# A change to a kernel

A Trainium2 kernel in Tile for eight cores. Each change is traced through the code before it is run; then its result is given, and at the end why.

## The inputs

From the reference program:

~~~python
kernel_name = 'mk_hybrid_d1_jaxref_r8_d49a73'
~~~

The reference program's inputs, by name, type and shape, before any split over the cores:

~~~text
L0_attn_a_x: bfloat16 [1, 1024, 256]
L0_attn_a_Wq: bfloat16 [256, 256]
L0_attn_a_bq: bfloat16 [256]
L0_attn_a_Bq: bfloat16 [16, 256]
L0_attn_a_Aq: bfloat16 [256, 16]
L0_attn_a_Wk: bfloat16 [256, 256]
L0_attn_a_bk: bfloat16 [256]
L0_attn_a_Bk: bfloat16 [16, 256]
L0_attn_a_Ak: bfloat16 [256, 16]
L0_attn_a_Wv: bfloat16 [256, 256]
L0_attn_a_bv: bfloat16 [256]
L0_attn_a_Bv: bfloat16 [16, 256]
L0_attn_a_Av: bfloat16 [256, 16]
L0_attn_a_Wo: bfloat16 [256, 256]
L0_attn_a_bo: bfloat16 [256]
L0_attn_a_Bo: bfloat16 [16, 256]
L0_attn_a_Ao: bfloat16 [256, 16]
L0_attn_b_Wqkv: bfloat16 [256, 16, 48]
L0_attn_b_bqkv: bfloat16 [16, 48]
L0_attn_b_Wout: bfloat16 [16, 16, 256]
L0_attn_b_bout: bfloat16 [256]
L0_ffn_w1: bfloat16 [1024, 256]
L0_ffn_b1: bfloat16 [1024]
L0_ffn_w2: bfloat16 [256, 1024]
L0_ffn_b2: bfloat16 [256]
~~~

## The kernel

This version passes the check below.

~~~python
from concourse import mybir
import concourse.bass as bass
from concourse.masks import make_identity
F32 = mybir.dt.float32
BF = mybir.dt.bfloat16
H16 = mybir.dt.float16
AF = mybir.ActivationFunctionType
ALU = mybir.AluOpType
AX = mybir.AxisListType
ET = mybir.EngineType
ALL = [list(range(8))]
C8 = ("core_a", "core_b", "hbm")
EXPSET = "natural_log_exp_and_others"
def input_shard_spec():
    spec = {f"L0_attn_a_W{n}": (C8, None) for n in "qkv"}
    spec |= {f"L0_attn_a_A{n}": (C8, None) for n in "qkv"}
    spec |= {f"L0_attn_a_b{n}": (C8,) for n in "qkv"}
    spec["L0_ffn_w1"] = (C8, None)
    spec["L0_ffn_w2"] = (None, C8)
    return spec
def kernel(tc, ins, outs):
    with tc.sbuf_pool(name="sb", bufs=1) as sb, tc.sbuf_pool(name="wk", bufs=2) as wk, tc.psum_pool(name="ps", bufs=1) as ps:
        body(tc, ins, outs, sb, wk, ps)
def body(tc, ins, outs, sb, wk, ps):
    nc = tc.nc
    out = outs[0]
    x = ins["L0_attn_a_x"][0]
    a = lambda k: ins["L0_attn_a_" + k]
    b = lambda k: ins["L0_attn_b_" + k]
    f = lambda k: ins["L0_ffn_" + k]
    S_ = lambda shape, dt=F32, nm="S": ps.tile(shape, dt, tag="S", bufs=2, name=nm)
    U_ = lambda shape, dt=F32, nm="U": ps.tile(shape, dt, tag="U", bufs=3, name=nm)
    V_ = lambda shape, dt=F32, nm="V": ps.tile(shape, dt, tag="V", bufs=1, name=nm)
    PE, ACT, DVE, POOL = nc.tensor, nc.scalar, nc.vector, nc.gpsimd
    xs = [sb.tile([128, 4, 256], BF, name=f"x{c}") for c in range(2)]
    astk = sb.tile([96, 48], BF, name="astk")
    wstk = sb.tile([96, 256], BF, name="wstk")
    bstk = sb.tile([48, 256], BF, name="bstk")
    bqk = sb.tile([128, 2], BF, name="bqk")
    bv1 = sb.tile([128, 32], BF, name="bv1")
    w1s = sb.tile([128, 256], BF, name="w1s")
    w2s = sb.tile([128, 2, 128], BF, name="w2s")
    wof = sb.tile([128, 2, 256], BF, name="wof")
    bof = sb.tile([16, 256], BF, name="bof")
    aos = sb.tile([128, 2, 16], BF, name="aos")
    b1r = sb.tile([128, 128], BF, name="b1r")
    br = sb.tile([128, 256], BF, name="br")
    bvr = sb.tile([16, 16], BF, name="bvr")
    wv = sb.tile([128, 2, 16, 16], BF, name="wv")
    wout = sb.tile([128, 2, 256], BF, name="wout")
    xo = sb.tile([128, 256], BF, name="xo")
    idb = sb.tile([128, 128], BF, name="idb")
    xv = x.rearrange("(p n) d -> p n d", n=8)
    sem = {k: tc.alloc_semaphore("ld_" + k) for k in ("w", "a", "b", "x0", "x1", "f", "o", "m")}
    sched = tc.manual_schedule(engines={ET.PE, ET.Activation, ET.DVE, ET.Pool})
    with sched:
        DVE.memset(astk[:], 0.0)
        DVE.memset(b1r[:], 0.0)
        DVE.memset(br[:], 0.0)
        DVE.memset(bqk[:], 0.0)
        for r in (32, 96):
            DVE.memset(bqk[r : r + 1, 1:2], 1.0)
        with tc.tile_critical(name="loads", done={
            (sem["w"], 96): [wstk, bstk], (sem["a"], 48): [astk], (sem["b"], 80): [bqk, bv1],
            (sem["x0"], 16): [xs[0]], (sem["x1"], 16): [xs[1]],
            (sem["f"], 32): [w1s, w2s], (sem["o"], 48): [wof, bof, aos],
            (sem["m"], 16 * 8): [b1r, br, bvr, wv, wout],
        }):
            sy = nc.sync
            def ldx(c):
                sy.dma_start(out=xs[c][:], in_=xv[:, 4 * c : 4 * c + 4, :]).then_inc(sem[f"x{c}"], 16)
            for i, n in enumerate("qkv"):
                POOL.dma_start(out=astk[32 * i : 32 * i + 32, 16 * i : 16 * i + 16], in_=a("A" + n)[:, :]).then_inc(sem["a"], 16)
            ldx(0)
            for i, n in enumerate("qkv"):
                sy.dma_start(out=wstk[32 * i : 32 * i + 32, :], in_=a("W" + n)[:, :]).then_inc(sem["w"], 16)
            ldx(1)
            for i, n in enumerate("qkv"):
                sy.dma_start(out=bstk[16 * i : 16 * i + 16, :], in_=a("B" + n)[:, :]).then_inc(sem["w"], 16)
            for i, v in enumerate((a("bq"), a("bk"))):
                for h in range(2):
                    sy.dma_start(out=bqk[64 * h : 64 * h + 16, i : i + 1], in_=v[16 * h : 16 * h + 16].unsqueeze(1)).then_inc(sem["b"], 16)
            sy.dma_start(out=bv1[:], in_=a("bv")[:].unsqueeze(0).broadcast_to([128, 32])).then_inc(sem["b"], 16)
            sy.dma_start(out=w1s[:], in_=f("w1")[:, :]).then_inc(sem["f"], 16)
            sy.dma_start(out=w2s[:], in_=f("w2").rearrange("(m p) f -> p m f", p=128)).then_inc(sem["f"], 16)
            sy.dma_start(out=wof[:], in_=a("Wo").rearrange("(m p) f -> p m f", p=128)).then_inc(sem["o"], 16)
            sy.dma_start(out=bof[:], in_=a("Bo")[:, :]).then_inc(sem["o"], 16)
            sy.dma_start(out=aos[:], in_=a("Ao").rearrange("(m p) f -> p m f", p=128)).then_inc(sem["o"], 16)
            for m in range(2):
                sy.dma_start(out=wv[:, m], in_=b("Wqkv")[128 * m : 128 * m + 128, :, 32:48]).then_inc(sem["m"], 16)
            sy.dma_start(out=wout[:], in_=b("Wout").rearrange("(m h) d o -> (h d) m o", m=2)).then_inc(sem["m"], 16)
            sy.dma_start(out=b1r[0:8, :], in_=f("b1")[:].rearrange("(r f) -> r f", r=8)).then_inc(sem["m"], 16)
            for i, v in enumerate((a("bo"), f("b2"), b("bout"))):
                sy.dma_start(out=br[i : i + 1, :], in_=v[:].unsqueeze(0)).then_inc(sem["m"], 16)
            sy.dma_start(out=bvr[:], in_=b("bqkv")[:, 32:48]).then_inc(sem["m"], 16)
        make_identity(nc, idb[:])
        ACT.preload_act_table_set(EXPSET)
        warm = sb.tile([128, 512], H16, name="warm")
        DVE.memset(warm[:], 0.0)
        wt = sb.tile([128, 2, 6, 64], H16, name="wt")
        DVE.memset(wt[:], 0.0)
        mxb = sb.tile([128, 8, 128], H16, name="mxb")
        DVE.memset(mxb[:], 0.0)
        va = sb.tile([128, 8, 34], H16, name="va")
        for col in (0, 33):
            DVE.memset(va[:, :, col : col + 1], 1.0)
        def busy(k, bank=U_):
            dm = bank([128, 512], F32, "dm")
            for _ in range(k):
                PE.matmul(dm[:], warm[:, 0:128], warm[:], start=True, stop=True)
        busy(8)
        epsb = sb.tile([128, 1], F32, name="epsb")
        DVE.memset(epsb[:], 1e-5)
        neg1 = sb.tile([128, 2, 1], F32, name="neg1")
        DVE.memset(neg1[:], -1.0)
        ones = sb.tile([128, 128], H16, name="ones")
        DVE.memset(ones[:], 1.0)
        cneg = sb.tile([128, 128], H16, name="cneg")
        DVE.memset(cneg[:], -1.0 / 256.0)
        onesf = sb.tile([128, 128], F32, name="onesf")
        DVE.memset(onesf[:], 1.0 / 262144.0)
        idh = sb.tile([128, 128], H16, name="idh")
        ACT.copy(idh[:], idb[:])
        idf = sb.tile([128, 128], F32, name="idf")
        ids = sb.tile([96, 96], BF, name="ids")
        ACT.copy(ids[:], idb[0:96, 0:96])
        ACT.mul(ids[0:32, :], idb[0:32, 0:96], 0.25)
        v0 = V_([128, 512], F32, "v0")
        at_ps, wt_ps, cm_ps = v0[0:48, 0:96], v0[:, 96:288].rearrange("p (m c) -> p m c", m=2), v0[:, 288:384]
        at = sb.tile([48, 96], H16, name="at")
        wtr = sb.tile([128, 2, 96], H16, name="wtr")
        def wt1():
            PE.matmul(at_ps, astk[:], ids[:], start=True, stop=True)
            ACT.mul(at[:], at_ps, 0.5)
        def wt2():
            for m in range(2):
                PE.matmul(wt_ps[:, m], wstk[:, 128 * m : 128 * m + 128], ids[:], start=True, stop=False)
                PE.matmul(wt_ps[:, m], bstk[:, 128 * m : 128 * m + 128], at[:], start=False, stop=True)
            ACT.copy(wtr[:], wt_ps)
        def wt3():
            for m in range(2):
                PE.matmul(cm_ps, cneg[:], wtr[:, m, :], start=(m == 0), stop=(m == 1))
            g6 = lambda ap: ap.rearrange("p m (g k) -> p m g k", k=16)
            DVE.tensor_tensor(wt[:, :, :, 0:16], g6(wtr[:]), g6(cm_ps.unsqueeze(1).broadcast_to([128, 2, 96])), ALU.add)
            POOL.tensor_scalar(bqf[:, 0:1], bqk[:, 0:1], 0.25, None, ALU.mult)
            POOL.tensor_copy(bqf[:, 1:2], bqk[:, 1:2])
        bqf = sb.tile([128, 2], F32, name="bqf")
        xT = sb.tile([128, 2, 8, 128], H16, name="xT")
        dg = sb.tile([128, 8, 128], H16, name="dg")
        QT = sb.tile([128, 8, 128], H16, name="QT")
        KT = sb.tile([128, 8, 128], H16, name="KT")
        QaT = sb.tile([128, 8, 128], H16, name="QaT")
        mv = sb.tile([128, 8, 2], F32, name="mv")
        rs = sb.tile([128, 8], F32, name="rs")
        lnv = sb.tile([128, 8], F32, name="lnv")
        def stats(c):
            sts = [wk.tile([128, 6], F32, name="st", tag="st", bufs=4) for _ in range(2)]
            for j in range(2):
                n = 2 * c + j
                DVE.bn_stats(sts[j][:], xs[n // 4][:, n % 4, :])
            for j in range(2):
                DVE.bn_aggr(mv[:, 2 * c + j, :], sts[j][:])
        def rstd(h):
            sl = slice(4 * h, 4 * h + 4)
            ACT.activation(lnv[:, sl], mv[:, sl, 1], AF.Ln, bias=epsb[:])
            ACT.activation(rs[:, sl], lnv[:, sl], AF.Exp, scale=-0.5)
        def diag(n, act):
            if act:
                ACT.activation(dg[:, n, :], idh[:], AF.Copy, scale=rs[:, n : n + 1])
            else:
                DVE.tensor_scalar(dg[:, n, :], idh[:], rs[:, n : n + 1], None, ALU.mult)
        def xTp(c):
            xp = U_([128, 2, 2, 128], F32, "xp")
            for j in range(2):
                n = 2 * c + j
                for m in range(2):
                    PE.matmul(xp[:, m, j], xs[n // 4][:, n % 4, 128 * m : 128 * m + 128], dg[:, n, :], start=True, stop=True)
            return xp
        def xTe(c, xp):
            ACT.copy(xT[:, :, 2 * c : 2 * c + 2], xp[:])
        def proj(bank, i, lo, hi):
            pr = bank([128, hi - lo, 128], F32, "pr")
            for m in range(2):
                PE.matmul(pr[:], wt[:, m, 2 * i : 2 * i + 2], xT[:, m, lo:hi], start=(m == 0), stop=(m == 1))
            return pr
        def proje(pr, i, lo, hi, act):
            dst = (QT, KT)[i][:, lo:hi]
            if act:
                ACT.activation(dst, pr[:], AF.Identity, bias=bqf[:, i : i + 1])
            else:
                DVE.tensor_scalar(dst, pr[:], bqf[:, i : i + 1], None, ALU.add)
        def vproj():
            v_ps = V_([128, 8, 32], F32, "v_ps")
            for n in range(8):
                for m in range(2):
                    PE.matmul(v_ps[:, n], xT[:, m, n], wt[:, m, 4:6, 0:16], start=(m == 0), stop=(m == 1))
            vt = sb.tile([128, 8, 32], F32, name="vt")
            ACT.copy(vt[:], v_ps[:])
            POOL.tensor_add(va[:, :, 1:33], vt[:], bv1[:].unsqueeze(1).broadcast_to([128, 8, 32]))
        stats(0)
        stats(1)
        wt1()
        rstd(0)
        diag(0, True)
        diag(1, True)
        wt2()
        busy(2)
        x0 = xTp(0)
        stats(2)
        stats(3)
        diag(2, False)
        diag(3, False)
        wt3()
        x1 = xTp(1)
        busy(2, V_)
        rstd(1)
        xTe(0, x0)
        xTe(1, x1)
        for n in range(4, 8):
            diag(n, False)
        k0 = proj(S_, 1, 0, 4)
        x2 = xTp(2)
        proje(k0, 1, 0, 4, False)
        xTe(2, x2)
        x3 = xTp(3)
        k1 = proj(U_, 1, 4, 6)
        xTe(3, x3)
        q0 = proj(S_, 0, 0, 2)
        k2 = proj(U_, 1, 6, 8)
        proje(k1, 1, 4, 6, True)
        proje(q0, 0, 0, 2, False)
        proje(k2, 1, 6, 8, True)
        pid = nc.scalar.partition_id()
        nc.scalar.dma_start(out=xo[:], in_=xv[:, bass.ds(pid, 1), :].rearrange("p o d -> p (o d)"))
        obuf = sb.tile([128, 8, 34], F32, name="obuf")
        on = sb.tile([128, 8, 2, 16], H16, name="on")
        pts = {}
        hd = lambda h: slice(64 * h, 64 * h + 64)
        def S(n, h):
            s = S_([128, 1024], F32, "s")
            for c in range(2):
                PE.matmul(s[:, 512 * c : 512 * c + 512], QT[hd(h), n, :], KT[hd(h), 4 * c : 4 * c + 4, :], start=True, stop=True)
                yield
            DVE.tensor_reduce(mxb[:, n, 64 * h + 32 : 64 * h + 33], s[:], AX.X, ALU.max, negate=True)
            yield
        def tr(n):
            bank = U_([128, 512], F32, "qa")
            PE.matmul(bank[:], warm[:, 0:128], warm[:], start=True, stop=True)
            qa = bank[:, 0:128]
            PE.matmul(qa, idh[:], QT[:, n, :], start=True, stop=False)
            PE.matmul(qa, mxb[:, n, :], idh[:], start=False, stop=True)
            ACT.copy(QaT[:, n, :], qa)
        def ST(n, u):
            h, c = UNITS[u]
            s2 = U_([128, 4, 128], F32, "s2")
            for k in range(4):
                PE.matmul(s2[:, k, :], KT[hd(h), 4 * c + k, :], QaT[hd(h), n, :], start=True, stop=True)
            pts[n, u] = s2
        UNITS = ((1, 0), (1, 1), (0, 0), (0, 1))
        def both(*gens):
            for _ in zip(*gens):
                pass
        def EX(n, u):
            pt = wk.tile([128, 4, 128], H16, name="pt", tag="pt", bufs=10)
            ACT.activation(pt[:], pts[n, u][:], AF.Exp)
            pts[n, u] = pt
        def O_(n):
            return v1[:, n % 2, 0:34]
        def PV(n, us):
            for u in us:
                h, c = UNITS[u]
                for k in range(4):
                    PE.matmul(O_(n)[:, 17 * h : 17 * h + 17], pts[n, u][:, k, :], va[:, 4 * c + k, 17 * h : 17 * h + 17], start=(u == 0 and k == 0), stop=(u == 3 and k == 3))
        def fin(n):
            r = wk.tile([128, 2, 1], F32, name="r", tag="r")
            if n < 6:
                ACT.copy(obuf[:, n], O_(n))
                POOL.tensor_tensor(r[:], obuf[:, n, 0:34:33].unsqueeze(2), neg1[:], ALU.pow)
                POOL.tensor_mul(on[:, n], obuf[:, n, 1:33].rearrange("p (h d) -> p h d", h=2), r[:].broadcast_to([128, 2, 16]))
            else:
                DVE.reciprocal(r[:], O_(n)[:, 0:34:33].unsqueeze(2))
                DVE.tensor_mul(on[:, n], O_(n)[:, 1:33].rearrange("p (h d) -> p h d", h=2), r[:].broadcast_to([128, 2, 16]))
        ssum = sb.tile([128, 2], F32, name="ssum")
        ssall = sb.tile([128, 8, 2], F32, name="ssall")
        wom = sb.tile([128, 2, 256], H16, name="wom")
        tern = sb.tile([128, 2, 256], BF, name="tern")
        wmine = sb.tile([128, 2, 256], BF, name="wmine")
        wall = sb.tile([128, 8, 512], BF, name="wall")
        so = sb.tile([16, 256], H16, name="so")
        mB = sb.tile([128, 2, 256], H16, name="mB")
        bvT = sb.tile([16, 128], H16, name="bvT")
        def w_sums():
            for i, w in ((0, w1s[:]), (1, w2s[:].rearrange("p a b -> p (a b)"))):
                junk = wk.tile([128, 256], BF, name="junk", tag="junk")
                ACT.activation(junk[:], w, AF.Abs, accum_out=ssum[:, i : i + 1])
            with tc.collective(replica_groups=ALL, shared_outs=[ssall[:]], sems=1) as cc:
                (recv,) = cc.sems
                cc.remote_dma_broadcast_einops(ssall[:], ssum[:], remote_sem=recv, repeat="R p f -> S p R f")
                cc.wait_inc(recv, 16, acquire=[ssall[:]])
        aoT = sb.tile([16, 256], BF, name="aoT")
        def w_wo1():
            ao_ps = U_([16, 2, 128], F32, "ao_ps")
            for m in range(2):
                PE.matmul(ao_ps[:, m], aos[:, m, :], idb[:], start=True, stop=True)
            ACT.mul(aoT[:], ao_ps[:].rearrange("p a b -> p (a b)"), 0.5)
        def w_wo2():
            wo_ps = U_([128, 2, 256], F32, "wo_ps")
            for i in range(2):
                PE.matmul(wo_ps[:, i, :], bof[:, 128 * i : 128 * i + 128], aoT[:], start=(i == 0), stop=False)
            for i in range(2):
                for m in range(2):
                    PE.matmul(wo_ps[:, i, 128 * m : 128 * m + 128], wof[:, m, 128 * i : 128 * i + 128], idb[:], start=False, stop=(i == 1 and m == 1))
            return wo_ps
        def w_tern1():
            t_ps = U_([128, 16], F32, "t_ps")
            PE.matmul(t_ps[:], onesf[:], ssall[:].rearrange("p r t -> p (r t)"), start=True, stop=True)
            t8 = sb.tile([128, 8, 2], F32, name="t8")
            ACT.copy(t8[:].rearrange("p r t -> p (r t)"), t_ps[:])
            t4 = sb.tile([128, 4, 2], F32, name="t4")
            POOL.tensor_add(t4[:], t8[:, 0:4], t8[:, 4:8])
            t2 = sb.tile([128, 2, 2], F32, name="t2")
            POOL.tensor_add(t2[:], t4[:, 0:2], t4[:, 2:4])
            t1 = sb.tile([128, 2], F32, name="t1")
            POOL.tensor_add(t1[:], t2[:, 0], t2[:, 1])
            th = sb.tile([128, 2], F32, name="th")
            POOL.tensor_scalar(th[:], t1[:], 1e-8, 0.5, ALU.max, ALU.mult)
            nth = sb.tile([128, 2], F32, name="nth")
            POOL.tensor_scalar(nth[:], th[:], -1.0, None, ALU.mult)
            for i, w in ((0, w1s[:]), (1, w2s[:].rearrange("p a b -> p (a b)"))):
                g1 = wk.tile([128, 256], BF, name="g1", tag="g1")
                POOL.tensor_scalar(g1[:], w, th[:, i : i + 1], None, ALU.is_gt)
                g2 = wk.tile([128, 256], BF, name="g2", tag="g2")
                POOL.tensor_scalar(g2[:], w, nth[:, i : i + 1], None, ALU.is_lt)
                POOL.tensor_tensor(tern[:, i, :], g1[:], g2[:], ALU.subtract)
        def w_tern2():
            tp = U_([128, 2, 256], F32, "tp")
            for i in range(2):
                for m in range(2):
                    PE.matmul(tp[:, i, 128 * m : 128 * m + 128], tern[:, i, 128 * m : 128 * m + 128], idb[:], start=True, stop=True)
            ACT.copy(wmine[:], tp[:])
            with tc.collective(replica_groups=ALL, shared_outs=[wall[:]], sems=1) as cc:
                (recv,) = cc.sems
                cc.remote_dma_broadcast_einops(wall[:], wmine[:].rearrange("p a b -> p (a b)"), remote_sem=recv, repeat="R p f -> S p R f")
                cc.wait_inc(recv, 16, acquire=[wall[:]])
        sv = sb.tile([128, 2, 16], H16, name="sv")
        sel = sb.tile([128, 16], BF, name="sel")
        def w_sel():
            l4 = sb.tile([128, 4, 16], BF, name="l4")
            l2 = sb.tile([128, 2, 16], BF, name="l2")
            i8 = idb[:].rearrange("p (h d) -> p h d", d=16)
            POOL.tensor_add(l4[:], i8[:, 0:4], i8[:, 4:8])
            POOL.tensor_add(l2[:], l4[:, 0:2], l4[:, 2:4])
            POOL.tensor_add(sel[:], l2[:, 0], l2[:, 1])
            POOL.tensor_copy(idf[:], idb[:])
        def w_b1():
            s8 = sb.tile([128, 2, 8, 16], F32, name="s8")
            s4 = sb.tile([128, 2, 4, 16], F32, name="s4")
            s2_ = sb.tile([128, 2, 2, 16], F32, name="s2_")
            POOL.tensor_add(s8[:], wv[:, :, 0:8], wv[:, :, 8:16])
            POOL.tensor_add(s4[:], s8[:, :, 0:4], s8[:, :, 4:8])
            POOL.tensor_add(s2_[:], s4[:, :, 0:2], s4[:, :, 2:4])
            POOL.tensor_add(sv[:], s2_[:, :, 0], s2_[:, :, 1])
        svT = sb.tile([16, 384], H16, name="svT")
        def w_b2():
            so_ps = U_([16, 256], F32, "so_ps")
            for m in range(2):
                PE.matmul(so_ps[:], sel[:], wout[:, m, :], start=(m == 0), stop=(m == 1))
            ACT.copy(so[:], so_ps[:])
        def w_b3():
            bb = U_([16, 512], F32, "bb")
            for m in range(2):
                PE.matmul(bb[:, 128 * m : 128 * m + 128], sv[:, m], idh[:], start=True, stop=True)
            PE.matmul(bb[:, 256:384], bvr[:], ones[0:16, :], start=True, stop=True)
            ACT.copy(svT[:], bb[:, 0:384])
        def w_b4():
            m_ps = S_([128, 2, 256], F32, "m_ps")
            for m in range(2):
                PE.matmul(m_ps[:, m], svT[:, 128 * m : 128 * m + 128], so[:], start=True, stop=True)
            ACT.copy(mB[:], m_ps[:])
        def open_X(i):
            X = S_([128, 256], F32, "X")
            PE.matmul(X[:], idh[:, i : i + 1].broadcast_to([128, 128]), br[:], start=True, stop=False)
            return X
        def open_h():
            hp = [U_([128, 4, 128], F32, "hp") for _ in range(2)]
            for c in range(2):
                PE.matmul(hp[c][:], b1r[:], idh[:, 4 * c : 4 * c + 4].unsqueeze(2).broadcast_to([128, 4, 128]), start=True, stop=False)
            return hp
        both(S(0, 0), S(0, 1))
        q1 = proj(U_, 0, 2, 6)
        proje(q1, 0, 2, 6, True)
        vproj()
        q2 = proj(U_, 0, 6, 8)
        proje(q2, 0, 6, 8, True)
        v1 = V_([128, 4, 128], F32, "v1")
        w_sel()
        w_sums()
        w_wo1()
        busy(2)
        w_b1()
        both(S(1, 0))
        wo_ps = w_wo2()
        w_b2()
        both(S(1, 1))
        tr(0)
        ACT.copy(wom[:], wo_ps[:])
        nothing = lambda: iter(range(3))
        for n in range(8):
            for u in range(4):
                if u % 2 == 0:
                    s = S(n + 2, u // 2) if n < 6 else nothing()
                next(s)
                ST(n, u)
                EX(n, u)
                if u % 2 == 1:
                    next(s)
                if u == 1:
                    if n >= 1:
                        PV(n - 1, range(4))
                        fin(n - 1)
                    if n < 7:
                        tr(n + 1)
                    if n == 1:
                        w_tern1()
                    if n == 4:
                        w_tern2()
        busy(2)
        PV(7, range(4))
        fin(7)
        w_b3()
        hp = open_h()
        w_b4()
        X = open_X(0)
        PE.matmul(X[:], idb[:], xo[:], start=False, stop=False)
        busy(3, V_)
        OR = sb.tile([128, 8, 32], H16, name="OR")
        with tc.collective(replica_groups=ALL, shared_outs=[OR[:]], sems=1) as cc:
            (recv,) = cc.sems
            cc.remote_dma_broadcast_einops(OR[:], on[:].rearrange("p n h d -> p n (h d)"), remote_sem=recv, rearrange="R p S f -> S p R f")
            cc.wait_inc(recv, 16, acquire=[OR[:]])
        tpo = V_([128, 2, 128], H16, "tpo")
        ORf = OR[:].rearrange("p r c -> p (r c)")
        for m in range(2):
            PE.transpose(tpo[:, m], ORf[:, 128 * m : 128 * m + 128], idh[:])
        orT = sb.tile([128, 2, 128], H16, name="orT")
        DVE.tensor_copy(orT[:], tpo[:])
        for m in range(2):
            PE.matmul(X[:], orT[:, m], wom[:, m], start=False, stop=(m == 1))
        def norm_T(X, i, opened=lambda Y: None, normed=lambda: None):
            Y = open_X(i)
            opened(Y)
            busy(2, V_)
            st = wk.tile([128, 6], F32, name="st2", tag="st2")
            DVE.bn_stats(st[:], X[:])
            m_ = wk.tile([128, 2], F32, name="mv2", tag="mv2")
            DVE.bn_aggr(m_[:], st[:])
            xf = wk.tile([128, 256], F32, name="xf", tag="xf")
            DVE.tensor_copy(xf[:], X[:])
            lv = wk.tile([128, 1], F32, name="lv", tag="lv")
            ACT.activation(lv[:], m_[:, 1:2], AF.Ln, bias=epsb[:])
            rr = wk.tile([128, 1], F32, name="rr", tag="rr")
            ACT.activation(rr[:], lv[:], AF.Exp, scale=-0.5)
            normed()
            PE.matmul(Y[:], idf[:], xf[:], start=False, stop=False)
            xn = wk.tile([128, 256], H16, name="xn", tag="xn")
            xt = wk.tile([128, 2, 128], H16, name="xt", tag="xt")
            tps = [V_([128, 128], H16, "tp0"), U_([128, 128], H16, "tp1")]
            for m in range(2):
                sl = slice(128 * m, 128 * m + 128)
                DVE.tensor_scalar(xn[:, sl], xf[:, sl], m_[:, 0:1], rr[:], ALU.subtract, ALU.mult)
                PE.transpose(tps[m][:], xn[:, sl], idh[:])
            for m in range(2):
                DVE.tensor_copy(xt[:, m], tps[m][:])
            return xt, Y
        def ffn(X, hp):
            xt, Y = norm_T(X, 1, normed=lambda: ACT.preload_act_table(AF.Gelu))
            g = wk.tile([128, 8, 128], H16, name="g", tag="g")
            for c in range(2):
                for m in range(2):
                    for k in range(4):
                        PE.matmul(hp[c][:, k, :], wall[:, 4 * c + k, 128 * m : 128 * m + 128], xt[:, m, :], start=False, stop=(m == 1 and k == 3))
            for c, p, q in ((0, 0, 2), (0, 2, 4), (1, 0, 2), (1, 2, 4)):
                ACT.activation(g[:, 4 * c + p : 4 * c + q, :], hp[c][:, p:q], AF.Gelu)
            for ft in range(8):
                PE.matmul(Y[:], g[:, ft, :], wall[:, ft, 256:512], start=False, stop=(ft == 7))
            return Y
        X = ffn(X, hp)
        ACT.preload_act_table_set(EXPSET)
        xt, Y = norm_T(X, 2, lambda Y: PE.matmul(Y[:], svT[:, 256:384], so[:], start=False, stop=False))
        for m in range(2):
            PE.matmul(Y[:], xt[:, m, :], mB[:, m, :], start=False, stop=(m == 1))
        hp = open_h()
        X = ffn(Y, hp)
        x4 = sb.tile([128, 256], BF, name="x4")
        DVE.tensor_copy(x4[:], X[:])
        every = sb.tile([128, 8, 256], BF, name="every")
        with tc.collective(replica_groups=ALL, shared_outs=[every[:]], sems=1) as cc:
            (recv,) = cc.sems
            cc.remote_dma_broadcast_einops(every[:], x4[:], remote_sem=recv, repeat="R p f -> S p R f")
            cc.wait_inc(recv, 16, acquire=[every[:]])
        nc.sync.dma_start(out=out[0].rearrange("(p n) d -> p n d", n=8), in_=every[:])
~~~

## The check

Each version is built for the chip and then run in the instruction-level simulator with its race detector on. The run must end, and the outputs must be finite and agree with the reference within bounds. A version can fail by a data race, a semaphore race, a deadlock, NaN or inf, wrong values, a read of memory that it has not written, or a refusal by the build. The simulator fills memory that was never written with NaN and refuses most reads of bytes that still belong to an earlier tile. Tile gives a tile its slot at its first write; tiles of one tag take their slots in the order in which the code first writes them, while other ready work may be reordered; a deadlock over slots is found when the kernel is built.

## Change 1, to the kernel above

~~~diff
--- before.py
+++ after.py
@@ -218,11 +218,11 @@
         xTe(1, x1)
         for n in range(4, 8):
             diag(n, False)
+        x2 = xTp(2)
+        x3 = xTp(3)
         k0 = proj(S_, 1, 0, 4)
-        x2 = xTp(2)
         proje(k0, 1, 0, 4, False)
         xTe(2, x2)
-        x3 = xTp(3)
         k1 = proj(U_, 1, 4, 6)
         xTe(3, x3)
         q0 = proj(S_, 0, 0, 2)
@@ -244,9 +244,8 @@
             DVE.tensor_reduce(mxb[:, n, 64 * h + 32 : 64 * h + 33], s[:], AX.X, ALU.max, negate=True)
             yield
         def tr(n):
-            bank = U_([128, 512], F32, "qa")
-            PE.matmul(bank[:], warm[:, 0:128], warm[:], start=True, stop=True)
-            qa = bank[:, 0:128]
+            bank = U_([128, 128], F32, "qa")
+            qa = bank[:]
             PE.matmul(qa, idh[:], QT[:, n, :], start=True, stop=False)
             PE.matmul(qa, mxb[:, n, :], idh[:], start=False, stop=True)
             ACT.copy(QaT[:, n, :], qa)
@@ -289,10 +288,16 @@
         so = sb.tile([16, 256], H16, name="so")
         mB = sb.tile([128, 2, 256], H16, name="mB")
         bvT = sb.tile([16, 128], H16, name="bvT")
+        wabs = sb.tile([128, 2, 256], BF, name="wabs")
+        def w_abs():
+            for i, w in ((0, w1s[:]), (1, w2s[:].rearrange("p a b -> p (a b)"))):
+                POOL.tensor_scalar(wabs[:, i, :], w, 0.0, None, ALU.abs_max)
         def w_sums():
-            for i, w in ((0, w1s[:]), (1, w2s[:].rearrange("p a b -> p (a b)"))):
-                junk = wk.tile([128, 256], BF, name="junk", tag="junk")
-                ACT.activation(junk[:], w, AF.Abs, accum_out=ssum[:, i : i + 1])
+            ss_ps = V_([128, 2], F32, "ss_ps")
+            for i in range(2):
+                for m in range(2):
+                    PE.matmul(ss_ps[:, i : i + 1], wabs[:, i, 128 * m : 128 * m + 128], ones[:, 0:1], start=(m == 0), stop=(m == 1))
+            ACT.copy(ssum[:], ss_ps[:])
             with tc.collective(replica_groups=ALL, shared_outs=[ssall[:]], sems=1) as cc:
                 (recv,) = cc.sems
                 cc.remote_dma_broadcast_einops(ssall[:], ssum[:], remote_sem=recv, repeat="R p f -> S p R f")
@@ -386,21 +391,21 @@
             for c in range(2):
                 PE.matmul(hp[c][:], b1r[:], idh[:, 4 * c : 4 * c + 4].unsqueeze(2).broadcast_to([128, 4, 128]), start=True, stop=False)
             return hp
+        w_sel()
+        w_abs()
         both(S(0, 0), S(0, 1))
+        w_wo1()
         q1 = proj(U_, 0, 2, 6)
         proje(q1, 0, 2, 6, True)
-        vproj()
         q2 = proj(U_, 0, 6, 8)
         proje(q2, 0, 6, 8, True)
+        w_sums()
+        both(S(1, 0))
+        w_b2()
+        vproj()
         v1 = V_([128, 4, 128], F32, "v1")
-        w_sel()
-        w_sums()
-        w_wo1()
-        busy(2)
         w_b1()
-        both(S(1, 0))
         wo_ps = w_wo2()
-        w_b2()
         both(S(1, 1))
         tr(0)
         ACT.copy(wom[:], wo_ps[:])
@@ -411,15 +416,17 @@
                     s = S(n + 2, u // 2) if n < 6 else nothing()
                 next(s)
                 ST(n, u)
-                EX(n, u)
+                if u < 3:
+                    EX(n, u)
                 if u % 2 == 1:
                     next(s)
-                if u == 1:
+                if u == 3:
+                    if n < 7:
+                        tr(n + 1)
+                    EX(n, 3)
                     if n >= 1:
                         PV(n - 1, range(4))
                         fin(n - 1)
-                    if n < 7:
-                        tr(n + 1)
                     if n == 1:
                         w_tern1()
                     if n == 4:
~~~

### Trace

1. The diff, hunk by hunk.
 - `x2 = xTp(2)` and `x3 = xTp(3)` move ahead of `k0 = proj(S_, 1, 0, 4)`: PE order and tag U.
 - `tr`: the filler matmul goes and the U tile shrinks to [128,128].
 - New SBUF tile `wabs`, with `w_abs` on Pool. `w_sums` now reduces on PE into `ss_ps` (tag V) and copies to `ssum`; the `junk` tag goes.
 - Prologue: `w_sel`, `w_abs`, `w_wo1`, `w_sums`, `w_b2` and `vproj` are reordered; a `busy(2)` goes.
 - Main loop: `EX(n, 3)`, `tr(n + 1)`, `PV(n - 1)`, `fin` and `w_tern1/2` all run at u == 3.

2. Do two early xTp calls block tag U? U holds 3 one-bank slots. First writes run dm, dm, x0, x1, x2, x3, k1, k2. The dm tiles have no reader and free after their matmuls. x2 and x3 need two slots beyond x1, so one of them needs x0 back. `xTe(0, x0)` and `xTe(1, x1)` stand on ACT before both calls and wait only on PE work already issued. k1 then needs one release from x1 or x2, and `xTe(2, x2)` is issued before it; k2 follows `xTe(3, x3)`. No cycle.

3. Do x2 and x3 have their data? They read `dg` 4..7, written by `diag(n, False)` on DVE just ahead. That needs `rs` from `rstd(1)`, which stands on ACT before `xTe(0, x0)`. DVE's `proje(k0...)` comes after the diags, so PE waiting on `dg` does not wait on anything behind it. `k0` reads `xT[:, m, 0:4]`, covered by the two earlier evacuations.

4. `tr` without the filler. Does any read byte lose its writer? `qa` is the whole [128,128] tile. The first matmul, `start=True`, is idh (128×128) against `QT[:, n, :]`, so all 128 partitions and 128 columns are written; the second adds `mxb[:, n, :]`. `ACT.copy` reads exactly that. By the Trainium skill's PSUM page, the first-matmul flag clears written-bits over the bank and overwrites, so stale bits from the slot's earlier tile cannot add. The rest of the bank is never read.

5. `w_abs`: `POOL.tensor_scalar(wabs[:, i, :], w, 0.0, None, ALU.abs_max)`. Both operands lie in SBUF, so Pool's PSUM ban is not touched. Shapes are [128,256] on both sides; w2s flattens 2×128. max(|w|, 0) is |w|, exact in BF. The sources come from the loads guarded by `(sem["f"], 32)`, two DMAs of 16, and w1s and w2s are listed there. Whether Pool accepts abs_max the Trainium skill does not say; nothing printed forbids it, and it stays a small residue.

6. New `w_sums` arithmetic. For i = 0: m = 0 takes lhsT columns 0..127, K = 128 partitions, rhs `ones[:, 0:1]`, output `ss_ps[:, 0:1]` with start; m = 1 adds columns 128..255. For i = 1, start clears the bank's bits, but group 0 is closed and its data stays, as only bits are cleared. Column 1 is then overwritten and added to. `ssum[c, i]` is thus a column sum instead of a row sum. `w_tern1` multiplies by `onesf` across all 128 partitions, so the total is unchanged: 128×256 magnitudes per weight and core. `ones` holds 1.0 from DVE long before. BF against H16 on PE already occurs in `bvr[:]` with `ones[0:16, :]`. Accumulation is fp32. All of `ss_ps` is written before `ACT.copy(ssum[:], ss_ps[:])`.

7. Tag V, one slot. First writes: v0, dm from `busy(2, V_)`, ss_ps, v_ps, v1. v0's last reader is the DVE add in `wt3`, issued before that busy. ss_ps is freed by `ACT.copy(ssum...)`, placed before `vproj`; v_ps by `ACT.copy(vt...)`, before v1's first write in PV(0). Each release precedes the next claimant, so the slot chain closes.

8. Moved readers. `w_b2` reads `sel`, now made by `w_sel` at the front of this Pool run, and `wout` under `(sem["m"], 128)`. The m count is 2+1+1+3+1 = 8 DMAs, which is 128. `w_wo1` reads aos and idb; `w_wo2` reads `aoT` later. `w_b1` writes `sv`, read only in `w_b3`. `va` is first read by PV(0) at n = 1, and `vproj` precedes the loop. `idf` is still written in `w_sel`. The ssum collective waits on Pool work issued ahead of it, on every core alike, whichever engine carries it.

9. Tags U and S through the prologue. U continues ao, q1, q2, so, wo, qa(0). Each of ao, q1, q2 and so has its ACT evacuation directly behind it. wo stays open over `tr(0)`; qa takes another slot, and `ACT.copy(wom[:], wo_ps[:])` precedes the loop. S: k0 and q0 are freed by DVE before S(0,0) and S(0,1); S(1,0) and S(1,1) follow their reductions. QT 1 comes from q0 (0:2), and S(2) needs q1 (2:6), already issued.

10. Main loop, n = 0. u = 0..2 write s2 and exponentiate each. At u = 3, s2(0,3) is written, then qa(1), then EX(0,3). Live U tiles at that moment are s2(0,3) and qa(1), with at most s2(0,2) draining: three. qa(1) can use an earlier slot, since EX(0,0) and EX(0,1) are ahead on ACT. ACT next copies QaT, then EX(0,3); the copy waits on PE matmuls placed after ST(0,3), and those do not wait on EX(0,3). No cycle. `tr(1)` reads `mxb[:, 1]`, reduced in the prologue.

11. Middle trip n = 4: `tr(5)` needs the reductions of S(5,0) and S(5,1), issued in trip 3. `w_tern2` takes U tile tp after EX(4,3). At n = 1, `w_tern1` takes t_ps, evacuated at once by ACT. Last trip n = 7: `nothing()` supplies three nexts, two used for each half; no tr; PV(6), fin(6), then PV(7) after the loop.

12. Tag pt, 10 slots: does the later PV exhaust it? After EX(n,3), pts of n-1 and n are live, 8 tiles. PV(n-1) then stands on PE directly. Even with PV slow, EX(n+1,0) and EX(n+1,1) take slots 9 and 10, and EX(n+1,2) waits for a PV already issued. That PV reads pts of trip n-1, long done.

13. PV and fin share v1's bank. PV(n) opens with `start=True` on the other parity's columns while fin(n-1) may read: Tile serialises same-bank accesses, and bits, not data, are cleared. fin(n-1) follows PV(n-1) at every trip.

14. Weighing: slots, writers, sums and order all close. The riskiest new access is `ss_ps` in the single V slot, closed by `ACT.copy(ssum[:], ss_ps[:])` ahead of `vproj`; beside it stands the unprinted legality of abs_max on Pool. The forecast is that the version passes.

Verdict before the run: it passes the check (chance of passing: 83 in 100).

### Result

The version was refused by the build.

~~~text
AssertionError: tensor_scalar on nc.gpsimd: op0=abs_max and op1=bypass must each be one of bypass, add, subtract, mult, max, min, is_equal, is_gt, is_ge, is_le, is_lt, the Pool engine's TENSOR_SCALAR op set (neuron-cc: NCC_IXCG966 "Instruction engine check failed (Pool)"; a bit-vector op pair is a Vector-engine-only form there, NCC_IBIR766). not_equal and the bit-vector ops run on nc.vector.tensor_scalar; divide, pow, mod and abs_max on neither engine's tensor_scalar
~~~

## Trying a fix

The message says that `tensor_scalar` on `nc.gpsimd` was given op0=abs_max with op1=bypass. Pool's TENSOR_SCALAR set holds bypass, add, subtract, mult, max, min and the compares, and abs_max is on neither engine's `tensor_scalar`. The call is the new line in `w_abs`, `POOL.tensor_scalar(wabs[:, i, :], w, 0.0, None, ALU.abs_max)`, which step 5 left open. Moving it to `DVE` would be refused too. A repair can put |w| into `wabs` with ops from the set. Since |w| = max(w, 0) - min(w, 0), two legal `tensor_scalar` calls and one Pool subtract supply it. The same subtract over BF tiles already stands in `w_tern1`. Going back to `AF.Abs` would return the work to ACT. No other printed line uses abs_max.

~~~diff
--- before.py
+++ after.py
@@ -292,5 +292,9 @@
         def w_abs():
             for i, w in ((0, w1s[:]), (1, w2s[:].rearrange("p a b -> p (a b)"))):
-                POOL.tensor_scalar(wabs[:, i, :], w, 0.0, None, ALU.abs_max)
+                wp = wk.tile([128, 256], BF, name="wp", tag="wp")
+                POOL.tensor_scalar(wp[:], w, 0.0, None, ALU.max)
+                wn = wk.tile([128, 256], BF, name="wn", tag="wn")
+                POOL.tensor_scalar(wn[:], w, 0.0, None, ALU.min)
+                POOL.tensor_tensor(wabs[:, i, :], wp[:], wn[:], ALU.subtract)
         def w_sums():
             ss_ps = V_([128, 2], F32, "ss_ps")
~~~

Both `tensor_scalar` ops are named in the message's set, and one of the two terms is always zero, so the BF result is exact. `wp` and `wn` have two buffers of 512 bytes each, 2 KiB a partition in all, against the 1 KiB that `junk` gave back. The build stopped at `w_abs`, so the reordered prologue and main loop are still unproved; their slots and writers close on recount. A pass is likely. Chance of passing: 86 in 100.

The patched version passed the check.

The run confirms that max, min and the Pool subtract build, and that the reordered prologue and main loop pass with them; the patched version was not run on a chip. The patch cures the fault for the check and keeps the absolute value on Pool and the sum on PE. It gives up the single Pool instruction per weight, for three and two scratch tags. No other printed line needs mending. The try says that Pool's set holds "the compares": the message leaves out `not_equal`, which runs on `nc.vector.tensor_scalar`.

## Why change 1 failed

The rule that decides the case is that each ALU op of a Pool `tensor_scalar` must be in the op set of that instruction; it comes from the build's message. Shapes, memories and order play no part, since the assertion is on the op pair. Before the change the magnitudes were taken by `ACT.activation` with `AF.Abs`, so no such op reached Pool.

On a chip. The build refuses this version, so no program exists and nothing reaches a chip.

The trace in hindsight. Step 5 stood at the guilty line, checked memory, shapes and exactness, and then left legality open as "a small residue" because "nothing printed forbids it". The file gave a narrower precedent. Every other Pool `tensor_scalar` in the passing kernel uses `ALU.mult`, `ALU.max`, `ALU.is_gt` or `ALU.is_lt`, and `ALU.pow` stands on Pool only in a `tensor_tensor`, another instruction. An op without precedent should have been the leading risk; the precedents alone do not prove a refusal.

Step 14 ranked `ss_ps` as riskiest and put the op second.

Step 11 miscounted: each half of a trip calls `next(s)` three times, once at its even u and twice at its odd u. All three items of `nothing()` are used, not two, and `iter(range(3))` is just long enough.

To carry over. When a change moves arithmetic to Pool's `tensor_scalar`, check each ALU op against that instruction's own op set; `abs_max` and `pow` are refused there, and use of an op in `tensor_tensor` proves nothing for it.
